# A change to a kernel

A Trainium2 kernel in raw Bass. Each change is traced through the code before it is run; then its result is given, and at the end why.

## The inputs

From the reference program:

~~~python
kernel_name = 'mk_metaformer_d1_conv_nchw128_r2_2fcd9e'
~~~

The reference program's inputs, by name, type and shape:

~~~text
x: float32 [4, 64, 32, 32]
L0_conv_offset_w: float32 [18, 64, 3, 3]
L0_conv_offset_b: float32 [18]
L0_conv_mask_w: float32 [9, 64, 3, 3]
L0_conv_mask_b: float32 [9]
L0_conv_weight: float32 [64, 64, 3, 3]
L0_conv_bn_gamma: float32 [64]
L0_conv_bn_beta: float32 [64]
L0_conv_bn_mean: float32 [64]
L0_conv_bn_var: float32 [64]
L0_ffn_sigma: float32 [16]
L0_ffn_phi: float32 [2048, 16]
L0_ffn_M_u: float32 [4, 3, 64, 64]
L0_ffn_M_phi_plus: float32 [4, 16, 64, 64]
L0_ffn_M_phi_minus: float32 [4, 16, 64, 64]
L0_ffn_log_weights: float32 [4]
L0_ffn_gumbel: float32 [4]
~~~

## The kernel

This version passes the check below. Parts that the changes do not touch are left out, as marked.

~~~python
import numpy as np
import concourse.bass as bass
from concourse import mybir
from contextlib import ExitStack
F32, F16, I32 = mybir.dt.float32, mybir.dt.float16, mybir.dt.int32
ALU, ACT, AX = mybir.AluOpType, mybir.ActivationFunctionType, mybir.AxisListType
P = 128
B, C, H, W = 4, 64, 32, 32
T = H * W
BP = B // 2
NJ = T // (2 * P)
NQ = BP * NJ
NR = 2 * NQ
BLK = 4
TAPS = 9
NOFF = 3 * TAPS
NCH = 32
ROW = 4 * C
SIDE = H + 1
PH, PW = H + 2, W + 2
K = 16
HALF = T // 2
BRANCHES = 4
HLEN = HALF + 2
HPAD = P + 2
HROW = HPAD + HALF + 2
START = 2
LN1_EPS, LN2_EPS, BN_EPS = 1e-6, 1e-5, 1e-5
U_SCALE = 32.0
PHI_SCALE = 256.0
# ... lines 31 to 36 stand in the diff
    with ctx:
        def sb(name, shape, dt=F32):
            return ctx.enter_context(nc.sbuf_tensor(name, shape, dt))
        def sem(name):
            return ctx.enter_context(nc.semaphore(name))
        def dram(name, shape, dt=F32):
            return nc.dram_tensor(name, shape, dt, kind="Internal").ap()
        def ap(a, offset, dims):
            return bass.AP(a.tensor, offset, dims)
# ... lines 46 to 54 stand in the diff
        ones = sb("ones", [K, P])
        off_bias = sb("off_bias", [P, NOFF])
        w_off_raw = sb("w_off_raw", [NOFF, C * TAPS])
        w_off_dup = sb("w_off_dup", [NOFF, TAPS, 2, C])
        w_off = sb("w_off", [P, TAPS, NCH])
        w_raw = sb("w_raw", [C, C * TAPS])
        w_scaled = sb("w_scaled", [C, TAPS * C])
        w_main = sb("w_main", [P, 5, C])
        bn_col = sb("bn_col", [C, 2])
        bn_row = sb("bn_row", [P, 4, C])
        x_both = sb("x_both", [P, 2 * BP * T])
        x_ch = x_both[:, 0:BP * T].rearrange("c (b t) -> c b t", b=BP)
        x_rev = x_both[:, BP * T:2 * BP * T].rearrange("c (b t) -> c b t", b=BP)
        x_tok = sb("x_tok", [P, NQ, 2, 2, C])
# ... lines 69 to 75 stand in the diff
        pos_i = sb("pos_i", [P, BLK, TAPS, 2], I32)
        corner = sb("corner", [P, BLK, TAPS, 2])
        frac = sb("frac", [P, BLK, TAPS, 2])
# ... lines 79 to 83 left out
        G = sb("G", [P, BLK, TAPS, ROW])
        V = sb("V", [P, 2, TAPS * C])
        n_store = sb("n_store", [P, NQ, 2, 2, C])
        vT = sb("vT", [P, 2, 5, P])
        expo = sb("expo", [P, 2, C])
        sil = sb("sil", [P, 2, C])
        cen = sb("cen", [P, 2, C])
        sq = sb("sq", [P, 2, C])
# ... lines 92 to 99 stand in the diff
        f_rows = sb("f_rows", [K, 2, 2, HROW], F16)
        f_diag = sb("f_diag", [K, K])
        sig = sb("sig", [P, 4, K])
        f_scale = sb("f_scale", [P, K])
        br = sb("br", [P, 10, BRANCHES])
        w_diag = sb("w_diag", [P, BRANCHES, 2, P])
        mu_raw = sb("mu_raw", [P, BRANCHES, 3 * C])
# ... lines 107 to 121 stand in the diff
            sem(n) for n in ("s_ident", "s_const", "s_woff", "s_w", "s_bn", "s_phi", "s_mats", "s_small"))
        zeroed, border_stored, padded_stored = sem("zeroed"), sem("border_stored"), [sem(f"padded_stored{i}") for i in range(BP)]
        table_stored = [sem(f"table_stored{i}") for i in range(BP)]
        x_reversed = sem("x_reversed")
        x_turned, x_copied, n_ready, n_turned, n_copied = (
            sem(n) for n in ("x_turned", "x_copied", "n_ready", "n_turned", "n_copied"))
        woff_ready, woff_turned, woff_copied = sem("woff_ready"), sem("woff_turned"), sem("woff_copied")
        w_ready, w_turned, w_copied = sem("w_ready"), sem("w_turned"), sem("w_copied")
# ... lines 130 to 136 stand in the diff
        idx_ready = sem("idx_ready")
        gathered = [sem(f"gathered{i}") for i in range(BLK)]
        v_ready = [sem(f"v_ready{i}") for i in range(2)]
        val_copied, y_done, y_exp, y_used, u_ready = (
            sem(n) for n in ("val_copied", "y_done", "y_exp", "y_used", "u_ready"))
        val_turned = sem("val_turned")
        u_turned, u_copied = sem("u_turned"), sem("u_copied")
        filt_loaded = [sem(f"filt_loaded{i}") for i in range(NSLOT)]
# ... lines 145 to 152 stand in the diff
        block = ctx.enter_context(nc.Block())
        @block.sync
        def _(sp):
            sp.dma_start(ident_swap[:], ident_in).then_inc(s_ident, 16)
            for bp in range(BP):
                sp.dma_start(x_ch[:, bp, :], ap(x, bp * 2 * C * T, [[T, P], [1, T]])).then_inc(s_x[bp], 16)
# ... lines 159 to 178 left out
            for bp in range(BP):
                sp.wait_ge(n_ready, bp + 1)
                for j in range(NJ):
                    for b2 in range(2):
                        b = 2 * bp + b2
                        dst = ap(padded, ((b * PH + 1 + H - 8 * (j + 1)) * PW + 1) * C, [[edge, 8], [2 * C, 16], [1, 2 * C]])
                        sp.dma_start(dst, n_store[:, 4 * bp + j, b2, :, :]).then_inc(padded_stored[bp], 16)
                sp.wait_ge(padded_stored[bp], 16 * 2 * NJ)
                for b in (2 * bp, 2 * bp + 1):
                    for cy in range(2):
# ... lines 189 to 217 stand in the diff
            pool.memset(zeros[:], 0.0).then_inc(zeroed, 1)
            pool.memset(n_pad[:], 0.0)
            pool.memset(w_off[:], 0.0).then_inc(zeroed, 1)
            pool.memset(uT[:, :, :, 0:1], 0.0).then_inc(zeroed, 1)
# ... lines 222 to 236 left out
        def _(dve):
# ... lines 238 to 242 left out
            def rsqrt(y, v, t):
                link(dve.tensor_scalar(t.bitcast(I32), v.bitcast(I32), 1, None, ALU.logical_shift_right))
                link(dve.tensor_scalar(y.bitcast(I32), t.bitcast(I32), -1.0, RSQRT_SEED, ALU.mult, ALU.add))
                for _ in range(3):
                    link(dve.scalar_tensor_tensor(t, y, -0.5, y, ALU.mult, ALU.mult))
                    link(dve.tensor_tensor(t, t, v, ALU.mult))
                    link(dve.scalar_tensor_tensor(y, t, 1.5, y, ALU.add, ALU.mult))
# ... lines 250 to 264 left out
            for bp in range(BP):
# ... lines 266 to 278 left out
                for p in range(2):
                    last = dve.tensor_copy(n_store[:, qs, :, 1 - p, :], n_tok[:, qs, p])
                last.then_inc(n_ready, 1)
            def offsets(bp):
# ... lines 283 to 289 stand in the diff
                m = mask[:, 4 * bp:4 * bp + 4].rearrange("s q k t -> s (q k t)")
                dve.wait_ge(mask_exp, bp + 1)
                link(dve.tensor_scalar(m, m, 1.0, None, ALU.add))
                link(dve.reciprocal(m, m))
            def positions(q, slot):
# ... lines 295 to 310 left out
                for cy in range(2):
                    dve.tensor_tensor(wts[:, slot, :, :, 2 * cy], my[:, cy], anti[:, :, :, 1], ALU.mult)
                    last = dve.tensor_tensor(wts[:, slot, :, :, 2 * cy + 1], my[:, cy], frac[:, :, :, 1], ALU.mult)
# ... lines 314 to 316 left out
            link(dve.tensor_reduce(br[:, 3, 0:1], br[:, 2, :], AX.X, ALU.max))
            dve.tensor_scalar(br[:, 4, :], br[:, 2, :], br[:, 3, 0:1], None, ALU.subtract).then_inc(br_ready, 1)
            for r in range(BRANCHES):
# ... lines 320 to 325 stand in the diff
            link(dve.tensor_reduce(br[:, 3, 3:4], br[:, 6, :], AX.X, ALU.max))
            link(dve.scalar_tensor_tensor(br[:, 7, :], br[:, 6, :], br[:, 3, 3:4], br[:, 8, :], ALU.is_ge, ALU.mult))
            link(dve.tensor_reduce(br[:, 3, 0:1], br[:, 7, :], AX.X, ALU.max))
# ... lines 329 to 331 left out
            for r in range(BRANCHES):
                for sign in range(2):
                    last = dve.tensor_scalar(w_diag[:, r, sign, :], ident, br[:, 9, r:r + 1], 1.0 - 2.0 * sign, ALU.mult, ALU.mult)
# ... lines 335 to 342 left out
            for par in range(2):
                row = f_rows[:, par, :, HPAD:HPAD + HALF]
                link(dve.tensor_scalar(row[:, 0, :], bank[par][0:K, :], f_max[:, 1:2], None, ALU.mult))
                last = dve.scalar_tensor_tensor(row[:, 1, :], bank[par][0:K, :], f_max[:, 1:2], row[:, 0, :], ALU.mult, ALU.subtract)
# ... lines 347 to 370 stand in the diff
            dve.scalar_tensor_tensor(f_scale[:], bank[4][:, 0:K], 1.0 / U_SCALE, sig[:, 3, :], ALU.mult, ALU.mult
                                     ).then_inc(f_scale_done, 1)
            offsets(1)
            masks(1)
            def weigh(q, slot, p, b2):
# ... lines 376 to 381 left out
                if b2 == 0:
                    dve.wait_ge(val_turned, START + 2 * q + p)
                dve.tensor_tensor(V[:, b2].rearrange("s (t c) -> s t c", c=C), G[:, k, :, 0:C], G[:, k, :, C:2 * C], ALU.add
                                  ).then_inc(v_ready[b2], 1)
            def finish(q, p):
# ... lines 387 to 394 stand in the diff
                dve.tensor_tensor(sil[:], y_ps.rearrange("s (b c) -> s b c", b=2), sil[:], ALU.mult).then_inc(y_used, 1)
                dve.wait_ge(y_used, START + r + 1)
                link(dve.tensor_tensor(x2, xs, sil[:], ALU.add))
                dve.sem_inc(dve_marks, 1)
                link(dve.tensor_reduce(st2[:, 0, :], x2, AX.X, ALU.add))
                link(dve.tensor_scalar(st2[:, 1, :], st2[:, 0, :], 1.0 / C, None, ALU.mult))
                link(dve.tensor_tensor(cen[:], x2, st2[:, 1, :].unsqueeze(2).broadcast_to([P, 2, C]), ALU.subtract))
                link(dve.tensor_tensor(sq[:], cen[:], cen[:], ALU.mult))
                link(dve.tensor_reduce(st2[:, 2, :], sq[:], AX.X, ALU.add))
# ... lines 404 to 413 stand in the diff
                for p in range(2):
                    weigh(q, slot, p, 0)
# ... lines 416 to 420 left out
                def link(ins, i=i, at0=at0):
                    steps[0] += 1
                    ins.then_inc(dve_step, 1)
                    dve.wait_ge(dve_step, steps[0] + per_loop * i)
# ... lines 425 to 432 left out
        def _(act):
# ... lines 434 to 438 left out
            for s in (u_copied, *conv_copied):
                act.sem_inc(s, START)
            for g in range(4):
                bp, jj = divmod(g, 2)
                act.wait_ge(x_turned, g + 1)
                act.copy(x_tok[:, 4 * bp + 2 * jj:4 * bp + 2 * jj + 2].rearrange("s q p b c -> s (q p b c)"),
                         bank[g][:]).then_inc(x_copied, 1)
# ... lines 446 to 462 stand in the diff
                    for p in range(2):
                        last = act.copy(n_pad[:, bp, 17 - 16 * jj:33 - 16 * jj, 2 - p:2 - p + W - 1:2],
                                        bank[2 * bp + jj][:, 256 * p:256 * p + 256].rearrange("c (y x) -> c y x", x=16))
                    last.then_inc(n_copied, 1)
            def lay_out_offsets(bp):
# ... lines 468 to 484 stand in the diff
            act.copy(w_main[0:C, 4, :], bank[6][0:C, 4 * C:5 * C]).then_inc(w_copied, 1)
            exp_masks(1)
# ... lines 487 to 493 stand in the diff
                act.wait_ge(val_turned, START + r + 1)
                for b2 in range(2):
                    act.copy(vT[:, b2, 0:4, :], val_ps[b2][:].rearrange("k (m s) -> k m s", m=4))
                act.copy(vT[0:C, :, 4, :], tail_ps[0:C, 0:256].rearrange("k (b s) -> k b s", b=2)).then_inc(val_copied, 1)
            def exp_y(r):
                act.wait_ge(y_done, r + 1)
                act.wait_ge(y_used, START + r)
                act.activation(expo[:], y_ps.rearrange("s (b c) -> s b c", b=2), ACT.Exp, scale=-1.0).then_inc(y_exp, 1)
            def copy_tokens(q, i):
                act.wait_ge(u_turned, START + 2 * q + i + 1)
                act.copy(uT[:, bass.ds(i, 1), q // NJ, 1 + P * (q % NJ):1 + P * (q % NJ) + P].rearrange("c o a -> c (o a)"),
                         val_ps[0][:, 0:P]).then_inc(u_copied, 1)
            act.wait_ge(f_scale_done, 1)
            with act.Fori(0, 2) as i:
# ... lines 508 to 540 stand in the diff
                pe.sem_inc(s, START)
            pe.wait_ge(s_ident, 16)
            for g in range(4):
                bp, jj = divmod(g, 2)
                if jj == 0:
                    pe.wait_ge(x_reversed, bp + 1)
                for j2 in range(2):
                    for p in range(2):
                        t = T - 255 - 256 * (2 * jj + j2) - p
                        last = pe.transpose(bank[g][:, P * (2 * j2 + p):P * (2 * j2 + p) + P], x_rev[:, bp, t:t + 255:2], ident)
                last.then_inc(x_turned, 1)
            pe.wait_ge(woff_ready, 1)
            for t in range(TAPS):
# ... lines 554 to 559 stand in the diff
                for jj in range(2):
                    for j2 in range(2):
                        for p in range(2):
                            last = pe.transpose(bank[2 * bp + jj][:, 256 * p + P * (1 - j2):256 * p + P * (1 - j2) + P],
                                                n_tok[:, 4 * bp + 2 * jj + j2, p].rearrange("s b c -> s (b c)"), ident)
                    last.then_inc(n_turned, 1)
            def convolve_offsets(bp):
# ... lines 567 to 582 stand in the diff
                if bp:
                    pe.wait_ge(off_copied, bp)
                for b2 in range(2):
                    for j2 in range(2):
# ... lines 587 to 604 stand in the diff
            pe.wait_ge(w_ready, 2)
            for m in range(5):
# ... lines 607 to 612 stand in the diff
            pe.wait_ge(s_mats, 16 * 6 * BRANCHES)
            for r in range(BRANCHES):
                for par in range(2):
                    if r:
                        pe.wait_ge(mats_ready, 2 * r - 1 + par)
# ... lines 618 to 625 left out
            def turn_values(r):
                for b2 in range(2):
                    pe.wait_ge(v_ready[b2], START + r + 1)
                pe.wait_ge(y_used, START + r)
                pe.wait_ge(u_copied, START + r)
                for b2 in range(2):
                    for m in range(4):
                        pe.transpose(val_ps[b2][:, P * m:P * m + P], V[:, b2, P * m:P * m + P], ident)
                    last = pe.transpose(tail_ps[0:C, P * b2:P * b2 + P], V[:, b2, 4 * P:4 * P + C], ident)
                last.then_inc(val_turned, 1)
            def convolve_values(r):
                pe.wait_ge(val_copied, r + 1)
                for b2 in range(2):
                    for m in range(5):
                        rows = min(P, (TAPS - 2 * m) * C + 1)
                        last = pe.matmul(y_ps[:, C * b2:C * b2 + C], vT[0:rows, b2, m, :], w_main[0:rows, m, :],
                                         start=(m == 0), stop=(m == 4))
                last.then_inc(y_done, 1)
            def turn_tokens(r):
                pe.wait_ge(u_ready, r + 1)
                pe.matmul(val_ps[0][:, 0:P], u_tok[:], swap, start=True, stop=True).then_inc(u_turned, 1)
            pe.wait_ge(w_copied, 1)
            pe.wait_ge(f_scale_done, 1)
            pe.wait_ge(zeroed, 3)
            with pe.Fori(0, 2) as i:
# ... lines 651 to 727 stand in the diff
_INS = ['x', 'L0_conv_offset_w', 'L0_conv_offset_b', 'L0_conv_mask_w', 'L0_conv_mask_b', 'L0_conv_weight',
        'L0_conv_bn_gamma', 'L0_conv_bn_beta', 'L0_conv_bn_mean', 'L0_conv_bn_var', 'L0_ffn_sigma', 'L0_ffn_phi',
        'L0_ffn_M_u', 'L0_ffn_M_phi_plus', 'L0_ffn_M_phi_minus', 'L0_ffn_log_weights', 'L0_ffn_gumbel']
def constants():
    s = P - 1 - np.arange(P)
    grid = np.zeros((P, 2 * NJ, NOFF), np.float32)
    for j in range(NJ):
        for p in range(2):
            for t in range(TAPS):
# ... lines 737 to 743 stand in the diff
    from concourse import mybir as _mybir
    from concourse.bass_utils import run_bass_kernel_spmd as _run
# ... lines 746 to 755 left out
~~~

## The check

Each version is built for the chip and then run in the instruction-level simulator with its race detector on. The run must end, and the outputs must be finite and agree with the reference within bounds. A version can fail by a data race, a semaphore race, a deadlock, NaN or inf, wrong values, a read of memory that it has not written, or a refusal by the build. The simulator fills memory that was never written with NaN and refuses most reads of bytes that still belong to an earlier tile. The race detector takes semaphore waits and drains, with what follows from them, as order. Queue order serves between TensorE's matmuls and transposes, except in the row-tile case below; on another engine it does not order a compute instruction's write after an earlier compute instruction's read, whatever the distance. It also counts as data races, when nothing orders them, two engines on one PSUM bank and 32-partition quadrant, reads included; two matmuls from different row tiles of one tiling mode into one bank and quadrant; and two Pool instructions in which different Q7 cores both read or both write the same 16 partitions, the cores being counted from each operand's start partition. A wait on an engine's compute instruction covers its earlier compute instructions. Most reads of SBUF or PSUM bytes last written under another tensor's name are refused, padding included.

## Change 1, to the kernel above

~~~diff
--- before.py
+++ after.py
@@ -31,6 +31,10 @@
 NSLOT = 4
 SEGS = [(0, HALF // 8), (HALF // 8, HALF // 4), (HALF // 4, HALF // 2), (HALF // 2, HALF)]
 RSQRT_SEED = float(0x5F3759DF)
+TAP_HALVES = (range(0, 5), range(5, 9))
+NCOL = P + 1
+WARM_UP = 6
+PASSES = [(n, tuple(range(n % NJ + 1))) for n in range(NQ - 1)] + [(NQ - 1, tuple(range(NJ - 1))), (NQ - 1, (NJ - 1,))]
 def metaformer_kernel(nc, x, offset_w, offset_b, mask_w, mask_b, weight, gamma, beta, mean, var,
                       sigma, phi, m_u, m_plus, m_minus, log_weights, gumbel, ident_in, grid_in, first_row_in, out):
     ctx = ExitStack()
@@ -46,9 +50,10 @@
         padded = dram("padded", [B, PH, PW, C])
         table = dram("corner_table", [B * SIDE * SIDE, ROW])
         hankel = dram("filter_rows", [K, 4, HROW], F16)
-        mix_d = dram("mix_matrices", [K, C, 4, 2, C])
-        ident_swap = sb("ident_swap", [P, 2, P])
+        mix_d = dram("mix_matrices", [K, C, 4, 3, C])
+        ident_swap = sb("ident_swap", [P, 3, P])
         ident, swap = ident_swap[:, 0, :], ident_swap[:, 1, :]
+        fold = ident_swap[:, 2, 0:C]
         grid = sb("grid", [P, 8, NOFF])
         first_row = sb("first_row", [P, NQ * BLK])
         zeros = sb("zeros", [P, PW * C // 16])
@@ -69,7 +74,7 @@
         n_tok = sb("n_tok", [P, NQ, 2, 2, C])
         n_pad = sb("n_pad", [P, BP, PH, PW])
         stat = sb("stat", [P, 6, 16])
-        off_ch = sb("off_ch", [2 * NCH, 2, 512])
+        off_ch = sb("off_ch", [P, 2, 512])
         offs = sb("offs", [P, NQ, BLK, NOFF])
         mask = sb("mask", [P, NQ, BLK, TAPS])
         pos = sb("pos", [P, BLK, TAPS, 2])
@@ -92,8 +97,8 @@
         st2 = sb("st2", [P, 6, 2])
         x2_tok = sb("x2_tok", [P, NR, 2, C])
         u_tok = sb("u_tok", [P, 2 * C])
-        u_hi = sb("u_hi", [P, NR, 2 * C], F16)
-        u_lo = sb("u_lo", [P, NR, 2 * C], F16)
+        u_hi = sb("u_hi", [P, NQ, 2, 2, C], F16)
+        u_lo = sb("u_lo", [P, NQ, 2, 2, C], F16)
         uT = sb("uT", [P, 2, BP, 1 + HALF])
         phi_sb = sb("phi_sb", [P, NJ, 2, K])
         f_max = sb("f_max", [K, 4])
@@ -107,15 +112,14 @@
         mu = sb("mu", [P, 4, 3, C])
         ring = sb("ring", [P, NSLOT * 2 * HLEN])
         ring_h = ring[:].bitcast(F16).rearrange("s (n p h c) -> s n p h c", n=NSLOT, p=2, h=2)
-        ring_m = sb("ring_m", [P, NSLOT, 2, 2, C])
+        ring_m = sb("ring_m", [P, NSLOT, 2 * 3 * C])
         u_conv = sb("u_conv", [P, 2, 2, 2, P])
-        o_raw = sb("o_raw", [P, 2, P])
-        o_sb = sb("o_sb", [C, 2, 2 * P])
+        o_sb = sb("o_sb", [P, 2, 2 * P])
         m_raw = ring[:, 0:BRANCHES * 2 * 8 * C].rearrange("d (r m k e) -> d r m k e", r=BRANCHES, m=2, k=8)
-        m_out = x_both[:].rearrange("d (k s p e) -> d k s p e", k=8, s=4, p=2)
+        m_out = x_both[:, 0:2 * 8 * 3 * C].rearrange("d (n k p e) -> d n k p e", n=2, k=8, p=3)
         bank = [ctx.enter_context(nc.psum_tensor(f"bank{i}", [P, 512], F32)) for i in range(8)]
         conv_ps, acc_ps = bank[0:2], bank[2:4]
-        val_ps, tail_ps, odd_ps = bank[4:6], bank[6], bank[7]
+        val_ps, tail_ps, off_ps = bank[4:6], bank[6], bank[7]
         y_ps = tail_ps[:, 256:256 + 2 * C]
         s_x = [sem(f"s_x{i}") for i in range(BP)]
         s_ident, s_const, s_woff, s_w, s_bn, s_phi, s_mats, s_small = (
@@ -130,7 +134,7 @@
         phi_turned, f_rows_ready, f_rows_stored = sem("phi_turned"), sem("f_rows_ready"), sem("f_rows_stored")
         diag_ready, f_scale_ready, f_scale_done = sem("diag_ready"), sem("f_scale_ready"), sem("f_scale_done")
         w_diag_ready, mats_summed = sem("w_diag_ready"), sem("mats_summed")
-        mats_ready, mats_stored, mu_ready = sem("mats_ready"), sem("mats_stored"), sem("mu_ready")
+        mats_ready, mats_stored, mu_ready = sem("mats_ready"), [sem(f"mats_stored{i}") for i in range(2)], sem("mu_ready")
         off_done, off_laid, off_turned, off_copied, mask_exp = (
             sem(n) for n in ("off_done", "off_laid", "off_turned", "off_copied", "mask_exp"))
         br_ready, br_exp = sem("br_ready"), sem("br_exp")
@@ -145,8 +149,7 @@
         filt_used = [sem(f"filt_used{i}") for i in range(NSLOT)]
         conv_done = [sem(f"conv_done{i}") for i in range(2)]
         conv_copied = [sem(f"conv_copied{i}") for i in range(2)]
-        out_raw, odd_done, out_copied, out_stored = (
-            sem(n) for n in ("out_raw", "odd_done", "out_copied", "out_stored"))
+        out_copied, out_stored = sem("out_copied"), [sem(f"out_stored{i}") for i in range(2)]
         dve_step = sem("dve_step")
         pool_marks, pe_marks, dve_marks, act_marks = (sem(f"{n}_marks") for n in ("pool", "pe", "dve", "act"))
         N_SMALL = 3
@@ -189,29 +192,39 @@
                         sp.dma_start(ap(table, b * SIDE * SIDE * ROW + cy * 2 * C, [[SIDE * ROW, SIDE], [ROW, SIDE], [1, 2 * C]]),
                                      ap(padded, (b * PH + cy) * edge, [[edge, SIDE], [C, SIDE], [1, 2 * C]])
                                      ).then_inc(table_stored[bp], 16)
+            for i, m in enumerate((m_plus, m_minus)):
+                for kh in range(2):
+                    for r in range(BRANCHES):
+                        sp.dma_start(m_raw[C * kh:C * kh + C, r, i, :, :],
+                                      ap(m, (r * K + 8 * kh) * C * C, [[C, C], [C * C, 8], [1, C]])).then_inc(s_mats, 16)
+            for half in range(2):
+                for r in range(BRANCHES):
+                    sp.dma_start(mu_raw[C * half:C * half + C, r, :],
+                                  ap(m_u, r * 3 * C * C, [[C, C], [C * C, 3], [1, C]])).then_inc(s_mats, 16)
             sp.wait_ge(f_rows_ready, 1)
             sp.dma_start(ap(hankel, 0, [[4 * HROW, K], [1, 4 * HROW]]), f_rows[:].rearrange("k p h c -> k (p h c)")
                          ).then_inc(f_rows_stored, 16)
-            sp.wait_ge(mats_ready, 8)
-            for kh in range(2):
-                sp.dma_start(ap(mix_d, 8 * kh * C * 8 * C, [[8 * C, C], [C * 8 * C, 8], [1, 8 * C]]),
-                             m_out[C * kh:C * kh + C, :, :, :, :]).then_inc(mats_stored, 16)
+            for r in range(BRANCHES):
+                sp.wait_ge(mats_ready, 2 * (r + 1))
+                for kh in range(2):
+                    sp.dma_start(ap(mix_d, 8 * kh * C * 12 * C + (3 - r) * 3 * C, [[12 * C, C], [C * 12 * C, 8], [1, 3 * C]]),
+                                 m_out[C * kh:C * kh + C, r % 2].rearrange("d k p e -> d k (p e)")).then_inc(mats_stored[r % 2], 16)
             sp.wait_ge(f_rows_stored, 16)
-            sp.wait_ge(mats_stored, 32)
-            for n in range(NQ):
-                j = n % NJ
-                ncol = 2 + P * (j + 1)
-                seg0, nseg = unit_ranges(j)
+            for stored in mats_stored:
+                sp.wait_ge(stored, 32 * BRANCHES // 2)
+            for m, (n, j2s) in enumerate(PASSES):
+                ncol = 2 + P * (n % NJ - j2s[0] + 1)
+                seg0, nseg = unit_ranges(n % NJ)
                 with sp.Fori(0, 2) as i:
                     for kk in range(8):
                         slot = kk % NSLOT
-                        sp.wait_ge(filt_used[slot], START + 4 * n + 2 * i + kk // NSLOT)
+                        sp.wait_ge(filt_used[slot], START + 4 * m + 2 * i + kk // NSLOT)
                         k = 8 * i + kk
                         sp.dma_start(ring_h[:, slot].rearrange("s p h c -> s (p h) c")[:, :, 0:ncol],
                                      ap(hankel, k * 4 * HROW + HPAD - 2 - (P - 1), [[1, P], [HROW, 4], [1, ncol]])
                                      ).then_inc(filt_loaded[slot], 16)
-                        sp.dma_start(ring_m[:, slot, 0:nseg, :, :],
-                                     ap(mix_d, k * C * 8 * C + seg0 * 2 * C, [[0, 2], [8 * C, C], [1, nseg * 2 * C]])
+                        sp.dma_start(ring_m[:, slot, 0:(3 * nseg - 1) * C],
+                                     ap(mix_d, k * C * 12 * C + seg0 * 3 * C, [[C, 2], [12 * C, C], [1, (3 * nseg - 1) * C]])
                                      ).then_inc(filt_loaded[slot], 16)
         @block.gpsimd
         def _(pool):
@@ -283,7 +296,7 @@
                 dve.wait_ge(off_turned, bp + 1)
                 for b2 in range(2):
                     dst = offs[:, 4 * bp:4 * bp + 4, b2::2, :].rearrange("s (g j) p n -> s g (j p) n", g=2)
-                    src = odd_ps[:, 256 * b2:256 * b2 + 256].rearrange("s (m g n) -> s g m n", m=4, g=2)
+                    src = off_ps[:, 256 * b2:256 * b2 + 256].rearrange("s (m g n) -> s g m n", m=4, g=2)
                     last = dve.tensor_tensor(dst, grid[:].rearrange("s (g m) n -> s g m n", g=2), src[:, :, :, 0:NOFF], ALU.subtract)
                 last.then_inc(off_copied, 1)
             def masks(bp):
@@ -320,6 +333,24 @@
                 dve.memset(br[:, 8, r:r + 1], float(BRANCHES - r))
             rsqrt(sig[:, 1, :], sig[:, 0, :], sig[:, 2, :])
             link(dve.tensor_tensor(sig[:, 1, :], sig[:, 1, :], sig[:, 0, :], ALU.mult))
+            offsets(0)
+            masks(0)
+            positions(0, 0)
+            dve.wait_ge(s_w, 16)
+            dve.wait_ge(s_bn, 16 * 6)
+            bn = bn_row[C:C + 1]
+            tmp = expo[C:C + 1]
+            link(dve.tensor_scalar(bn_col[:, 1:2], bn_col[:, 1:2], BN_EPS, None, ALU.add))
+            rsqrt(st2[0:C, 0, 0:1], bn_col[:, 1:2], st2[0:C, 1, 0:1])
+            link(dve.tensor_tensor(bn_col[:, 0:1], bn_col[:, 0:1], st2[0:C, 0, 0:1], ALU.mult))
+            dve.tensor_scalar(w_scaled[:].rearrange("o (t c) -> o t c", t=TAPS),
+                              w_raw[:].rearrange("o (c t) -> o t c", t=TAPS), bn_col[:, 0:1], None, ALU.mult
+                              ).then_inc(w_ready, 1)
+            link(dve.tensor_scalar(bn[:, 3, :], bn[:, 3, :], BN_EPS, None, ALU.add))
+            rsqrt(tmp[:, 0, :], bn[:, 3, :], tmp[:, 1, :])
+            link(dve.tensor_tensor(bn[:, 0, :], bn[:, 0, :], tmp[:, 0, :], ALU.mult))
+            link(dve.tensor_tensor(bn[:, 2, :], bn[:, 2, :], bn[:, 0, :], ALU.mult))
+            dve.tensor_tensor(w_main[C:C + 1, 4, :], bn[:, 1, :], bn[:, 2, :], ALU.subtract).then_inc(w_ready, 1)
             dve.wait_ge(br_exp, 1)
             link(dve.reciprocal(br[:, 3, 2:3], br[:, 3, 1:2]))
             link(dve.tensor_scalar(br[:, 6, :], br[:, 5, :], br[:, 3, 2:3], None, ALU.mult))
@@ -347,24 +378,6 @@
             last.then_inc(f_rows_ready, 1)
             link(dve.reciprocal(f_max[:, 2:3], f_max[:, 1:2]))
             dve.tensor_scalar(f_diag[:], ident[0:K, 0:K], f_max[:, 2:3], None, ALU.mult).then_inc(diag_ready, 1)
-            offsets(0)
-            masks(0)
-            positions(0, 0)
-            dve.wait_ge(s_w, 16)
-            dve.wait_ge(s_bn, 16 * 6)
-            bn = bn_row[C:C + 1]
-            tmp = expo[C:C + 1]
-            link(dve.tensor_scalar(bn_col[:, 1:2], bn_col[:, 1:2], BN_EPS, None, ALU.add))
-            rsqrt(st2[0:C, 0, 0:1], bn_col[:, 1:2], st2[0:C, 1, 0:1])
-            link(dve.tensor_tensor(bn_col[:, 0:1], bn_col[:, 0:1], st2[0:C, 0, 0:1], ALU.mult))
-            dve.tensor_scalar(w_scaled[:].rearrange("o (t c) -> o t c", t=TAPS),
-                              w_raw[:].rearrange("o (c t) -> o t c", t=TAPS), bn_col[:, 0:1], None, ALU.mult
-                              ).then_inc(w_ready, 1)
-            link(dve.tensor_scalar(bn[:, 3, :], bn[:, 3, :], BN_EPS, None, ALU.add))
-            rsqrt(tmp[:, 0, :], bn[:, 3, :], tmp[:, 1, :])
-            link(dve.tensor_tensor(bn[:, 0, :], bn[:, 0, :], tmp[:, 0, :], ALU.mult))
-            link(dve.tensor_tensor(bn[:, 2, :], bn[:, 2, :], bn[:, 0, :], ALU.mult))
-            dve.tensor_tensor(w_main[C:C + 1, 4, :], bn[:, 1, :], bn[:, 2, :], ALU.subtract).then_inc(w_ready, 1)
             rsqrt(sig[:, 3, :], sig[:, 1, :], sig[:, 2, :])
             link(dve.tensor_tensor(sig[:, 3, :], sig[:, 3, :], sig[:, 1, :], ALU.mult))
             dve.wait_ge(f_scale_ready, 1)
@@ -387,8 +400,9 @@
                 r = 2 * q + p
                 xs = x_tok[:, bass.ds(q, 1), p].rearrange("s o b c -> s (o b) c")
                 x2 = x2_tok[:, bass.ds(r, 1)].rearrange("s o b c -> s (o b) c")
-                hi = u_hi[:, bass.ds(r, 1)].rearrange("s o c -> s (o c)")
-                lo = u_lo[:, bass.ds(r, 1)].rearrange("s o c -> s (o c)")
+                hi = u_hi[:, bass.ds(q, 1), :, p].rearrange("s o b c -> s (o b) c")
+                lo = u_lo[:, bass.ds(q, 1), :, p].rearrange("s o b c -> s (o b) c")
+                u = u_tok[:].rearrange("s (b c) -> s b c", b=2)
                 dve.wait_ge(y_exp, r + 1)
                 link(dve.tensor_scalar(expo[:], expo[:], 1.0, None, ALU.add))
                 link(dve.reciprocal(sil[:], expo[:]))
@@ -404,10 +418,10 @@
                 link(dve.tensor_scalar(st2[:, 3, :], st2[:, 2, :], 1.0 / C, LN2_EPS, ALU.mult, ALU.add))
                 rsqrt(st2[:, 4, :], st2[:, 3, :], st2[:, 5, :])
                 dve.wait_ge(u_turned, START + r)
-                link(dve.tensor_tensor(u_tok[:].rearrange("s (b c) -> s b c", b=2), cen[:],
+                link(dve.tensor_tensor(u, cen[:],
                                        st2[:, 4, :].unsqueeze(2).broadcast_to([P, 2, C]), ALU.mult))
-                link(dve.tensor_scalar(hi, u_tok[:], U_SCALE, None, ALU.mult))
-                dve.scalar_tensor_tensor(lo, u_tok[:], U_SCALE, hi, ALU.mult, ALU.subtract).then_inc(u_ready, 1)
+                link(dve.tensor_scalar(hi, u, U_SCALE, None, ALU.mult))
+                dve.scalar_tensor_tensor(lo, u, U_SCALE, hi, ALU.mult, ALU.subtract).then_inc(u_ready, 1)
             def step(q, slot, last=False):
                 if not last:
                     positions(q + 1, 1 - slot)
@@ -446,17 +460,6 @@
             act.wait_ge(woff_turned, 1)
             act.wait_ge(zeroed, 2)
             act.copy(w_off[:, :, 0:NOFF], bank[6][:, 0:TAPS * NOFF].rearrange("c (t n) -> c t n", t=TAPS)).then_inc(woff_copied, 1)
-            for i, m in enumerate((m_plus, m_minus)):
-                for kh in range(2):
-                    for r in range(BRANCHES):
-                        act.dma_start(m_raw[C * kh:C * kh + C, r, i, :, :],
-                                      ap(m, (r * K + 8 * kh) * C * C, [[C, C], [C * C, 8], [1, C]])).then_inc(s_mats, 16)
-            for half in range(2):
-                for r in range(BRANCHES):
-                    act.dma_start(mu_raw[C * half:C * half + C, r, :],
-                                  ap(m_u, r * 3 * C * C, [[C, C], [C * C, 3], [1, C]])).then_inc(s_mats, 16)
-            act.wait_ge(br_ready, 1)
-            act.activation(br[:, 5, :], br[:, 4, :], ACT.Exp, accum_out=br[:, 3, 1:2]).then_inc(br_exp, 1)
             def lay_out_normalised(bp):
                 for jj in range(2):
                     act.wait_ge(n_turned, 2 * bp + jj + 1)
@@ -468,17 +471,19 @@
                 act.wait_ge(off_done, bp + 1)
                 if bp:
                     act.wait_ge(off_turned, bp)
-                act.copy(off_ch[:, 0, :], val_ps[0][0:2 * NCH, :])
-                act.copy(off_ch[:, 1, :], val_ps[1][0:2 * NCH, :]).then_inc(off_laid, 1)
+                act.copy(off_ch[:, 0, :], val_ps[0][:])
+                act.copy(off_ch[:, 1, :], val_ps[1][:]).then_inc(off_laid, 1)
             def exp_masks(bp):
                 act.wait_ge(off_copied, bp + 1)
                 qs = slice(4 * bp, 4 * bp + 4)
                 act.activation(mask[:, qs].rearrange("s q k t -> s (q k) t"),
                                offs[:, qs].rearrange("s q k n -> s (q k) n")[:, :, 2 * TAPS:NOFF], ACT.Exp).then_inc(mask_exp, 1)
             lay_out_normalised(0)
+            act.wait_ge(br_ready, 1)
+            act.activation(br[:, 5, :], br[:, 4, :], ACT.Exp, accum_out=br[:, 3, 1:2]).then_inc(br_exp, 1)
             lay_out_offsets(0)
+            exp_masks(0)
             lay_out_normalised(1)
-            exp_masks(0)
             lay_out_offsets(1)
             act.wait_ge(w_turned, 1)
             act.copy(w_main[:, 0:4, :], bank[6][:, 0:4 * C].rearrange("k (t o) -> k t o", t=4))
@@ -487,7 +492,12 @@
             for r in range(BRANCHES):
                 for par in range(2):
                     act.wait_ge(mats_summed, 3 * r + par + 1)
-                    act.copy(m_out[:, :, 3 - r, par, :], bank[par][:].rearrange("d (k e) -> d k e", k=8)).then_inc(mats_ready, 1)
+                    if par == 0 and r >= 2:
+                        act.wait_ge(mats_stored[r % 2], 32)
+                    sums = bank[par][:].rearrange("d (k e) -> d k e", k=8)
+                    if par == 0:
+                        act.copy(m_out[:, r % 2, :, 2, :], sums)
+                    act.copy(m_out[:, r % 2, :, par, :], sums).then_inc(mats_ready, 1)
                 act.wait_ge(mats_summed, 3 * r + 3)
                 act.copy(mu[:, 3 - r].rearrange("d i e -> d (i e)"), bank[2][:, 0:3 * C]).then_inc(mu_ready, 1)
             def copy_values(r):
@@ -508,33 +518,40 @@
                 copy_values(i)
                 exp_y(i)
                 copy_tokens(0, i)
-            for n in range(NQ):
-                with act.Fori(0, 2) as i:
-                    actions = {}
-                    if n + 1 < NQ:
-                        actions = {VALUES_AT: lambda: copy_values(2 * n + 2 + i), Y_AT: lambda: exp_y(2 * n + 2 + i),
-                                   TOKENS_AT: lambda: copy_tokens(n + 1, i)}
+            def copy_products(m, kk, i):
+                for b2 in range(2):
+                    act.wait_ge(conv_done[b2], 16 * m + 8 * i + kk + 1)
+                    act.sem_inc(act_marks, 1)
+                    for src in range(2):
+                        half = slice(C * src, C * src + C)
+                        c = conv_ps[b2][half, :]
+                        first, stride = ((1, NCOL), (NCOL, 1 - NCOL))[src]
+                        c = bass.AP(c.tensor, c.offset + first, [c.ap[0], [stride, 2], [1, P]])
+                        last = act.activation(u_conv[half, kk % 2, b2], c, ACT.Copy, scale=f_scale[half, bass.ds(8 * i + kk, 1)])
+                    last.then_inc(conv_copied[b2], 1)
+            for m, (n, j2s) in enumerate(PASSES):
+                def half_pass(i):
+                    r = hosted(m, i)
                     for kk in range(8):
-                        act.wait_ge(conv_done[kk % 2], 8 * n + 4 * i + kk // 2 + 1)
-                        act.sem_inc(act_marks, 1)
-                        act.activation(u_conv[:, kk % 2].rearrange("c t p a -> c (t p a)"), conv_ps[kk % 2][:], ACT.Copy,
-                                       scale=f_scale[:, bass.ds(8 * i + kk, 1)]).then_inc(conv_copied[kk % 2], 1)
-                        if kk in actions:
-                            actions[kk]()
-                act.wait_ge(filt_used[NSLOT - 1], START + 4 * (n + 1))
-                act.copy(o_raw[:, 0, :], acc_ps[0][:, 0:P])
-                act.copy(o_raw[:, 1, :], acc_ps[1][:, 0:P]).then_inc(out_raw, 1)
-                if n:
-                    act.wait_ge(out_stored, 16 * n)
-                o = o_sb[:].rearrange("e b (a p) -> e b a p", p=2)
-                act.wait_ge(out_raw, n + 1)
-                act.copy(o[:, :, :, 0], o_raw[0:C])
-                act.wait_ge(odd_done, n + 1)
-                act.copy(o[:, :, :, 1], odd_ps[0:C, 0:2 * P].rearrange("e (b a) -> e b a", b=2)).then_inc(out_copied, 1)
-                act.wait_ge(out_copied, n + 1)
-                act.dma_start(ap(out, (n // NJ) * 2 * C * T + 2 * P * (n % NJ), [[T, C], [C * T, 2], [1, 2 * P]]),
-                              o_sb[:]).then_inc(out_stored, 16)
-            act.wait_ge(out_stored, 16 * NQ)
+                        copy_products(m, kk, i)
+                        if r is not None and kk == VALUES_AT:
+                            copy_values(r)
+                        if r is not None and kk == Y_AT:
+                            exp_y(r)
+                        if r is not None and kk == TOKENS_AT:
+                            copy_tokens(n + 1 if m < NQ - 2 else NQ - 1, r % 2 if isinstance(r, int) else i)
+                run_halves(act, m, half_pass)
+                if j2s[-1] == n % NJ:
+                    act.wait_ge(filt_used[NSLOT - 1], START + 4 * (m + 1))
+                    if n >= 2:
+                        act.wait_ge(out_stored[n % 2], 16 * (n // 2))
+                    act.copy(o_sb[:, n % 2, :].rearrange("e (a p) -> e p a", p=2),
+                             acc_ps[n % 2][:, 0:2 * P].rearrange("e (p a) -> e p a", p=2)).then_inc(out_copied, 1)
+                    act.wait_ge(out_copied, n + 1)
+                    act.dma_start(ap(out, (n // NJ) * 2 * C * T + 2 * P * (n % NJ), [[T, P], [1, 2 * P]]),
+                                  o_sb[:, n % 2, :]).then_inc(out_stored[n % 2], 16)
+            for stored in out_stored:
+                act.wait_ge(stored, 16 * NQ // 2)
         @block.tensor
         def _(pe):
             for s in (val_turned, u_turned, *filt_used):
@@ -554,6 +571,8 @@
                 last = pe.transpose(bank[6][:, NOFF * t:NOFF * t + NOFF], w_off_dup[:, t].rearrange("o h c -> o (h c)"),
                                     ident[0:NOFF, 0:NOFF])
             last.then_inc(woff_turned, 1)
+            for _ in range(WARM_UP):
+                pe.matmul(off_ps[:], ident, x_ch[:, 0, 0:512], start=True, stop=True)
             def turn_normalised(bp):
                 pe.wait_ge(n_ready, bp + 1)
                 pe.wait_ge(x_copied, 2 * (bp + 1))
@@ -567,16 +586,22 @@
                 if bp:
                     pe.wait_ge(off_laid, bp)
                 pe.wait_ge(n_copied, 2 * (bp + 1))
-                for t in range(TAPS):
-                    dy, dx = divmod(t, 3)
-                    for jj in range(2):
-                        for b2 in range(2):
-                            half = slice(C * b2, C * b2 + C)
-                            y0, x0 = 18 - 16 * jj - dy, 2 - dx
-                            a = n_pad[half, bp, y0:y0 + 16, x0:x0 + W - 1:2]
-                            a = bass.AP(a.tensor, a.offset, [a.ap[0], [1, 2], *a.ap[1:]])
-                            last = pe.matmul(val_ps[b2][NCH * jj:NCH * jj + NCH, :], w_off[half, t, :], a,
-                                             start=(t == 0), stop=(t == TAPS - 1))
+                pe.wait_ge(woff_copied, 1)
+                for t in range(len(TAP_HALVES[0])):
+                    for b2 in range(2):
+                        for tg in range(2):
+                            if t == len(TAP_HALVES[tg]):
+                                continue
+                            tap = TAP_HALVES[tg][t]
+                            dy, dx = divmod(tap, 3)
+                            for jj in range(2):
+                                half = slice(C * b2, C * b2 + C)
+                                y0, x0 = 18 - 16 * jj - dy, 2 - dx
+                                a = n_pad[half, bp, y0:y0 + 16, x0:x0 + W - 1:2]
+                                a = bass.AP(a.tensor, a.offset, [a.ap[0], [1, 2], *a.ap[1:]])
+                                group = NCH * (2 * tg + jj)
+                                last = pe.matmul(val_ps[b2][group:group + NCH, :], w_off[half, tap, :], a,
+                                                 start=(t == 0), stop=(tap == TAP_HALVES[tg][-1]))
                 last.then_inc(off_done, 1)
             def turn_offsets(bp):
                 pe.wait_ge(off_laid, bp + 1)
@@ -587,18 +612,11 @@
                         for p in range(2):
                             col = 64 * (4 * b2 + 2 * j2 + p)
                             src = 256 * (1 - p) + P * (1 - j2)
-                            last = pe.transpose(odd_ps[:, col:col + 64], off_ch[:, b2, src:src + P], ident[0:64, 0:64])
+                            last = pe.matmul(off_ps[:, col:col + 64], off_ch[:, b2, src:src + P], fold, start=True, stop=True)
                 last.then_inc(off_turned, 1)
             turn_normalised(0)
-            pe.wait_ge(woff_copied, 1)
             convolve_offsets(0)
             turn_offsets(0)
-            pe.wait_ge(s_phi, 16)
-            pe.wait_ge(n_copied, 2)
-            for par in range(2):
-                for j in range(NJ):
-                    last = pe.transpose(bank[par][0:K, P * j:P * j + P], phi_sb[:, j, par, :], ident)
-            last.then_inc(phi_turned, 1)
             turn_normalised(1)
             convolve_offsets(1)
             turn_offsets(1)
@@ -607,6 +625,11 @@
                 rows = min(P, (TAPS - 2 * m) * C)
                 last = pe.transpose(bank[6][0:rows, C * m:C * m + C], w_scaled[:, P * m:P * m + rows], ident[0:C, 0:C])
             last.then_inc(w_turned, 1)
+            pe.wait_ge(s_phi, 16)
+            for par in range(2):
+                for j in range(NJ):
+                    last = pe.transpose(bank[par][0:K, P * j:P * j + P], phi_sb[:, j, par, :], ident)
+            last.then_inc(phi_turned, 1)
             pe.wait_ge(diag_ready, 1)
             pe.matmul(val_ps[0][:, 0:K], ones[:], f_diag[:], start=True, stop=True).then_inc(f_scale_ready, 1)
             pe.wait_ge(w_diag_ready, 1)
@@ -651,77 +674,83 @@
                 turn_values(i)
                 convolve_values(i)
                 turn_tokens(i)
-            for n in range(NQ):
+            for m, (n, j2s) in enumerate(PASSES):
                 bp, j = divmod(n, NJ)
                 seg0, nseg = unit_ranges(j)
+                acc = acc_ps[n % 2]
+                opens, closes = j2s[0] == 0, j2s[-1] == j
                 ranges = [(s, max(SEGS[s][0], P * j) - P * j, min(SEGS[s][1], P * j + P) - P * j)
                           for s in range(seg0, seg0 + nseg)]
                 def convolve(kk, i):
                     slot = kk % NSLOT
-                    pe.wait_ge(filt_loaded[slot], 32 * (4 * n + 2 * i + kk // NSLOT + 1))
-                    pe.wait_ge(conv_copied[kk % 2], START + 8 * n + 4 * i + kk // 2)
-                    for src in range(2):
-                        dst = conv_ps[kk % 2][:, P * src:P * src + P]
-                        dst = bass.AP(dst.tensor, dst.offset, [dst.ap[0], [P * (3 - 2 * src), 2], [1, P]])
-                        for j2 in range(j + 1):
-                            c0 = 2 + P * (j - j2)
+                    pe.wait_ge(filt_loaded[slot], 32 * (4 * m + 2 * i + kk // NSLOT + 1))
+                    for b2 in range(2):
+                        pe.wait_ge(conv_copied[b2], START + 16 * m + 8 * i + kk)
+                        for j2 in j2s:
+                            c0 = 1 + P * (j - j2)
                             for e, (u, part) in enumerate(((u_hi, 0), (u_hi, 1), (u_lo, 0))):
-                                h = ring_h[:, slot, 0, part, c0:c0 + P]
-                                h = bass.AP(h.tensor, h.offset, [h.ap[0], [2 * HLEN - src, 2], [1, P]])
-                                last = pe.matmul(dst, u[:, 2 * (NJ * bp + j2) + src, :], h,
-                                                 start=(j2 == 0 and e == 0), stop=(j2 == j and e == 2))
-                    last.then_inc(conv_done[kk % 2], 1)
+                                h = ring_h[:, slot, :, part, c0:c0 + NCOL]
+                                last = pe.matmul(conv_ps[b2][:, 0:2 * NCOL].rearrange("c (t a) -> c t a", t=2),
+                                                 u[:, NJ * bp + j2, b2].rearrange("s p c -> s (p c)"), h,
+                                                 start=(j2 == j2s[0] and e == 0), stop=(j2 == j2s[-1] and e == 2))
+                        last.then_inc(conv_done[b2], 1)
                 def mix(kk, i):
                     slot = kk % NSLOT
-                    pe.wait_ge(conv_copied[kk % 2], START + 8 * n + 4 * i + kk // 2 + 1)
+                    for b2 in range(2):
+                        pe.wait_ge(conv_copied[b2], START + 16 * m + 8 * i + kk + 1)
                     pe.sem_inc(pe_marks, 1)
-                    for par in range(2):
-                        for s, a0, a1 in ranges:
-                            for p in range(2):
-                                for b2 in range(2):
-                                    half = slice(C * b2, C * b2 + C)
-                                    last = pe.matmul(acc_ps[b2][C * p:C * p + C, a0:a1], ring_m[half, slot, s - seg0, par, :],
-                                                     u_conv[half, kk % 2, par, p, a0:a1], start=False, stop=False,
-                                                     skip_group_check=True)
-                    last.then_inc(filt_used[slot], 1)
-                if n:
-                    pe.wait_ge(out_raw, n)
-                    if n >= 2:
-                        pe.wait_ge(out_copied, n - 1)
-                    pe.matmul(odd_ps[0:C, 0:2 * P], ident[:, C:P], o_raw[:].rearrange("e b a -> e (b a)"),
-                              start=True, stop=True).then_inc(odd_done, 1)
-                pe.wait_ge(u_copied, START + 2 * n + 2)
-                for p in range(2):
-                    for b2 in range(2):
-                        pe.matmul(acc_ps[b2][C * p:C * p + C, 0:P], x2_tok[:, 2 * n + p, b2, :], swap,
-                                  start=True, stop=False, skip_group_check=True)
-                for lag in range(3):
+                    start = not closes and kk == 0 and isinstance(i, int) and i == 0
                     for s, a0, a1 in ranges:
                         for p in range(2):
-                            src, shift = (p - lag) % 2, (p - lag) // 2
-                            a = 1 + P * j + shift
+                            for b2 in range(2):
+                                first = ((s - seg0) * 3 + p) * C
+                                last = pe.matmul(acc[C * b2:C * b2 + C, P * p + a0:P * p + a1], ring_m[:, slot, first:first + C],
+                                                 u_conv[:, kk % 2, b2, p, a0:a1], start=start and p == 0, stop=False,
+                                                 skip_group_check=True)
+                    last.then_inc(filt_used[slot], 1)
+                if opens and n >= 2:
+                    pe.wait_ge(out_copied, n - 1)
+                if closes:
+                    pe.wait_ge(u_copied, START + 2 * n + 2)
+                    for p in range(2):
+                        pe.matmul(acc[:, P * p:P * p + P], x2_tok[:, 2 * n + p].rearrange("s b c -> s (b c)"), swap,
+                                  start=opens and p == 0, stop=False, skip_group_check=True)
+                    for lag in range(3):
+                        (src, shift), (src1, shift1) = [((p - lag) % 2, (p - lag) // 2) for p in range(2)]
+                        for s, a0, a1 in ranges:
                             for b2 in range(2):
                                 half = slice(C * b2, C * b2 + C)
-                                pe.matmul(acc_ps[b2][C * p:C * p + C, a0:a1], mu[half, s, lag, :],
-                                          uT[half, src, bp, a + a0:a + a1], start=False, stop=False, skip_group_check=True)
-                with pe.Fori(0, 2) as i:
-                    actions = {}
-                    if n + 1 < NQ:
-                        actions = {VALUES_AT: lambda: turn_values(2 * n + 2 + i), Y_AT: lambda: convolve_values(2 * n + 2 + i),
-                                   TOKENS_AT: lambda: turn_tokens(2 * n + 2 + i)}
+                                u = uT[half, src, bp, 1 + P * j + shift + a0:1 + P * j + shift + a1]
+                                u = bass.AP(u.tensor, u.offset, [u.ap[0], [(src1 - src) * BP * (1 + HALF) + shift1 - shift, 2], u.ap[-1]])
+                                pe.matmul(acc[half, 0:2 * P].rearrange("e (p a) -> e p a", p=2)[:, :, a0:a1], mu[half, s, lag, :], u,
+                                          start=False, stop=False, skip_group_check=True)
+                def half_pass(i):
+                    r = hosted(m, i)
                     for kk in range(8):
                         convolve(kk, i)
                         if kk:
                             mix(kk - 1, i)
-                        if kk in actions:
-                            actions[kk]()
+                        if r is not None and kk == VALUES_AT:
+                            turn_values(r)
+                        if r is not None and kk == Y_AT:
+                            convolve_values(r)
+                        if r is not None and kk == TOKENS_AT:
+                            turn_tokens(r)
                     mix(7, i)
-            pe.wait_ge(out_raw, NQ)
-            pe.wait_ge(out_copied, NQ - 1)
-            pe.matmul(odd_ps[0:C, 0:2 * P], ident[:, C:P], o_raw[:].rearrange("e b a -> e (b a)"),
-                      start=True, stop=True).then_inc(odd_done, 1)
+                run_halves(pe, m, half_pass)
 LINKS_PER_STEP = 61
 VALUES_AT, Y_AT, TOKENS_AT = 1, 3, 7
+def hosted(m, i):
+    if m < NQ - 2:
+        return 2 * m + 2 + i
+    return {(NQ - 2, 1): NR - 2, (NQ - 1, 0): NR - 1}.get((m, i))
+def run_halves(engine, m, body):
+    if m < NQ - 2:
+        with engine.Fori(0, 2) as i:
+            body(i)
+    else:
+        for i in range(2):
+            body(i)
 def unit_ranges(j):
     hit = [s for s, (a, b) in enumerate(SEGS) if a < P * (j + 1) and b > P * j]
     return hit[0], len(hit)
@@ -737,7 +766,7 @@
                 grid[:, 2 * j + p, 2 * t] = H + 1 - (8 * j + s // 16 + t // 3)
                 grid[:, 2 * j + p, 2 * t + 1] = W + 1 - (2 * (s % 16) + p + t % 3)
     first = np.array([(2 * (q // NJ) + k % 2) * SIDE * SIDE for q in range(NQ) for k in range(BLK)], np.float32)
-    return {"ident": np.stack([np.eye(P), np.eye(P)[::-1]], 1).astype(np.float32), "grid": grid, "first_row": np.tile(first, (P, 1))}
+    return {"ident": np.stack([np.eye(P), np.eye(P)[::-1], np.tile(np.eye(C), (2, 2))], 1).astype(np.float32), "grid": grid, "first_row": np.tile(first, (P, 1))}
 def kernel(**inputs):
     import numpy as _np
     import concourse.bacc as _bacc
~~~

### Trace

1. Hunks in order.
 - Constants TAP_HALVES, NCOL = 129, WARM_UP and PASSES (NQ = 8, so nine passes; n = 7 is split into j2 0..2 and j2 3).
 - mix_d has 3 blocks per segment, and ident_swap a third plane, `fold`.
 - off_ch has 128 rows; u_hi and u_lo become (q, b, p, c).
 - ring_m is 384 columns per slot; o_raw goes; o_sb is [P, 2, 256]; m_out is two slots of x_both.
 - bank 7 is renamed off_ps; mats_stored and out_stored become pairs; out_raw and odd_done go.
 - SP takes the m and mu loads, per-r mix stores and pass loops.
 - DVE moves offsets(0), masks(0), positions(0, 0) and weight folding ahead of f_rows.
 - ACT moves the branch Exp, copies three blocks, copies products per batch, and writes whole outputs.
 - PE gains warm-up matmuls, tap halves and `fold`; phi moves later; convolve, mix and mu are reshaped. `hosted` and `run_halves` are new.

2. Warm-up. `pe.matmul(off_ps[:], ident, x_ch[:, 0, 0:512]...)` follows PE's `wait_ge(x_reversed, bp + 1)` for both bp. The line producing x_rev is left out; its semaphore counts by 1, so an engine made it, apparently from x_ch. Bank 7 has no printed user before turn_offsets, which is later on the same PE queue. m_out later overwrites x_ch only after mats_summed, a later PE instruction.

3. Offsets. Groups sit at partitions 32*(2*tg+jj): 0, 32, 64, 96. Could row tiles collide? Row half b2 writes only val_ps[b2], so each bank sees one row tile. Each quadrant gets start at t == 0 and stop at tap 4 or 8. The last issued matmul is t=4, tg=0, b2=1, jj=1, and it carries off_done. All 128 rows are written, since w_off is zero-padded to 32 columns. `fold` is eye(64) stacked twice, so out[s, n] = row n + row n+64, which adds the two tap halves.

4. Start-up order. Does the move make a cycle? DVE posts br_ready, then offsets(0) waits off_turned. ACT: lay_out_normalised(0), branch Exp (br_ready is met), lay_out_offsets(0), exp_masks(0) needing off_copied 1, which DVE posts before waiting mask_exp. PE proceeds to turn_normalised(1), served by ACT after exp_masks(0). w_ready comes after masks(0); then phi, which DVE needs later. offsets(1) on DVE follows f_scale_done, and PE has by then run turn_offsets(1). No cycle. The waits for s_const and the issuers of s_w and s_bn are left out.

5. Removed waits. Phi writes banks 0 and 1 without its own `n_copied` wait, but convolve_offsets waits `n_copied, 2` and then 4 earlier on the queue. `woff_copied` moved inside convolve_offsets, which precedes every w_off read and the bank 6 reuse.

6. Mix stores. For r=2 ACT waits `mats_stored[0]` >= 32, exactly the two DMAs of r=0; r=3 uses slot 1. SP reaches those stores after f_rows_ready, which precedes the diag_ready that PE needs before the sums, so ACT is not stuck. The extra block-2 copy precedes the par 0 copy carrying mats_ready, and PE's wait for bank 0 covers it. SP ends with 64 on each: four DMAs of 16. m_raw lies in ring (4096 of 4112 columns) and is overwritten only after those waits. s_mats is 16 + 8 = 24 DMAs, which equals 6*4.

7. ring_m. A segment holds E, O, E. The DMA step `[C, 2]` starts the upper half one block later. At p=0 the lower half reads E and the upper O; at p=1, O and E. nseg is 2, 1, 1, 1 for j 0..3, so at most 320 of 384 columns; the last read ends at (3*nseg-1)*C. For seg 3 the DRAM end is 9C + C + 2C = 12C, inside the row.

8. Convolve. Stationary (p c) has 128 columns, moving 2 x 129 = 258 fp32 outputs, within one bank. c0 + NCOL = 130 + P*(j-j2) <= ncol; j=3, j2=0 gives 514 = HLEN, and pass 8 gives 130. Column 1 is zero shift. ACT, src 0: first 1, stride 129 (t0 to p0, t1 to p1). src 1: first 129, stride -128 (t1 shifted by one to p0, t0 to p1). That agrees with the E/O pairing. Is a negative step legal? The Trainium skill's SBUF page reports VectorE reads with a backward step; it says nothing of ScalarE or TensorE with one. Both new APs stay inside their tensors, and the instruction fields are elementwise steps.

9. Single-buffered conv banks. With g = 16m+8i+kk, PE waits conv_copied[b2] at 2+g, ACT waits conv_done[b2] at g+1. First trip: 2 from START. For g=1 PE needs 3, the copy of g=0. Last: g=143 needs 145. The mats copies out of banks 0 and 1 are ordered before g=0 through filt_loaded, SP's mats_stored and mats_ready. For u_conv[kk%2], convolve(kk+2) is issued after mix(kk), and its conv_done gates ACT's overwrite.

10. Accumulators. Does p=0's start destroy p=1? The x2 matmul with start clears the bank's bits on all rows; p=1 then overwrites clear bits, as the skill's PSUM page describes, and everything later adds. Pass 7 has no x2: mix(0, 0) starts at p == 0 for each b2, clearing partitions 0-63 and 64-127 separately; p=1 follows with clear bits. Pass 8 uses start False and adds. mu's row half b2 writes only partition half b2, so no quadrant has two row tiles. Strides for lags 0, 1, 2 are 1026, -1025, 1026, matching (src, shift) pairs; at j=0 shift -1 lands on the zeroed column 0.

11. Bank reuse. n >= 2 waits out_copied n-1, so bank n%2 was read. ACT copies after `filt_used[3]` reaches 2+4(m+1), the last mix. Between passes 7 and 8 ACT skips the copy since j2s[-1] is 2. Bank 2's earlier mu sums are read by ACT before the tokens that pass 0 awaits. o_sb slot: n=2 waits out_stored[0] >= 16; the end waits 64 each, four stores.

12. Hosted work. Passes 0..5 carry r = 2..13; pass 6 i=1 r=14; pass 7 i=0 r=15. Pass 6 needs u_copied 16, that is r up to 13. Pass 8 needs 18, met in pass 7. PE and ACT host at the same kk; each conv wait at kk needs copies ACT makes before blocking on hosted items. copy_tokens gets (7, 0) and (7, 1). No cycle.

13. Space grows about 1.5 KiB per partition (ring_m +2048, ident +512, o_raw -1024); the total cannot be formed, as lines are left out. Finish keeps its link count, so 61 still fits.

14. No fault is found in the printed lines. The riskiest new access is the start-less p=1 write in pass 7 onto old bits; `start=start and p == 0` for both b2 before p=1 closes it. The forecast is a pass, with residual risk in negative steps and the unseen wrapper and constant waits.

Verdict before the run: it passes the check (chance of passing: 84 in 100).

### Result

The version passed the check.

## Why change 1 passed

A near version failed with a semaphore race:

~~~text
SemaphoreRace: Activation (I-3750) waits for semaphore $137 mats_stored >= 32, which can be met by SP (I-132) (incremented it to 16), SP (I-133) (incremented it to 32) and also by SP (I-135) (incremented it to 48), SP (I-136) (incremented it to 64): on hardware the wait may pass after either.
~~~

From that version to this one (the hunks that bear on the fault; 2 others are left out):

~~~diff
--- before.py
+++ after.py
@@ -135,5 +135,5 @@
         diag_ready, f_scale_ready, f_scale_done = sem("diag_ready"), sem("f_scale_ready"), sem("f_scale_done")
         w_diag_ready, mats_summed = sem("w_diag_ready"), sem("mats_summed")
-        mats_ready, mats_stored, mu_ready = sem("mats_ready"), sem("mats_stored"), sem("mu_ready")
+        mats_ready, mats_stored, mu_ready = sem("mats_ready"), [sem(f"mats_stored{i}") for i in range(2)], sem("mu_ready")
         off_done, off_laid, off_turned, off_copied, mask_exp = (
             sem(n) for n in ("off_done", "off_laid", "off_turned", "off_copied", "mask_exp"))
@@ -150,5 +150,5 @@
         conv_done = [sem(f"conv_done{i}") for i in range(2)]
         conv_copied = [sem(f"conv_copied{i}") for i in range(2)]
-        out_copied, out_stored = sem("out_copied"), sem("out_stored")
+        out_copied, out_stored = sem("out_copied"), [sem(f"out_stored{i}") for i in range(2)]
         dve_step = sem("dve_step")
         pool_marks, pe_marks, dve_marks, act_marks = (sem(f"{n}_marks") for n in ("pool", "pe", "dve", "act"))
@@ -209,7 +209,8 @@
                 for kh in range(2):
                     sp.dma_start(ap(mix_d, 8 * kh * C * 12 * C + (3 - r) * 3 * C, [[12 * C, C], [C * 12 * C, 8], [1, 3 * C]]),
-                                 m_out[C * kh:C * kh + C, r % 2].rearrange("d k p e -> d k (p e)")).then_inc(mats_stored, 16)
+                                 m_out[C * kh:C * kh + C, r % 2].rearrange("d k p e -> d k (p e)")).then_inc(mats_stored[r % 2], 16)
             sp.wait_ge(f_rows_stored, 16)
-            sp.wait_ge(mats_stored, 32 * BRANCHES)
+            for stored in mats_stored:
+                sp.wait_ge(stored, 32 * BRANCHES // 2)
             for m, (n, j2s) in enumerate(PASSES):
                 ncol = 2 + P * (n % NJ - j2s[0] + 1)
@@ -493,5 +494,5 @@
                     act.wait_ge(mats_summed, 3 * r + par + 1)
                     if par == 0 and r >= 2:
-                        act.wait_ge(mats_stored, 32 * (r - 1))
+                        act.wait_ge(mats_stored[r % 2], 32)
                     sums = bank[par][:].rearrange("d (k e) -> d k e", k=8)
                     if par == 0:
@@ -544,11 +545,12 @@
                     act.wait_ge(filt_used[NSLOT - 1], START + 4 * (m + 1))
                     if n >= 2:
-                        act.wait_ge(out_stored, 16 * (n - 1))
+                        act.wait_ge(out_stored[n % 2], 16 * (n // 2))
                     act.copy(o_sb[:, n % 2, :].rearrange("e (a p) -> e p a", p=2),
                              acc_ps[n % 2][:, 0:2 * P].rearrange("e (p a) -> e p a", p=2)).then_inc(out_copied, 1)
                     act.wait_ge(out_copied, n + 1)
                     act.dma_start(ap(out, (n // NJ) * 2 * C * T + 2 * P * (n % NJ), [[T, P], [1, 2 * P]]),
-                                  o_sb[:, n % 2, :]).then_inc(out_stored, 16)
-            act.wait_ge(out_stored, 16 * NQ)
+                                  o_sb[:, n % 2, :]).then_inc(out_stored[n % 2], 16)
+            for stored in out_stored:
+                act.wait_ge(stored, 16 * NQ // 2)
         @block.tensor
         def _(pe):
~~~

The easiest place to break is reuse of `m_out` slot `r % 2`. ACT refills slot 0 for r=2 while SP's r=0 and r=1 stores may both be in flight. The near version put all stores on one `mats_stored` and waited `32 * (r - 1)`, which is 32 at r=2. Its message shows that 32 can be met by I-132 and I-133, and also by I-135 and I-136, likely the stores of r=0 and r=1. A count of 32 therefore did not show that slot 0 had been read out.

Now `.then_inc(mats_stored[r % 2], 16)` splits the counts, and `act.wait_ge(mats_stored[r % 2], 32)` can be met only by r=0's two stores. Those of r=2 need `mats_ready` 6, which ACT posts after this wait. SP's final wait is 64 on each, from four stores.

`out_stored` had the same shape: at n=2 a wait for 16 with stores 0 and 1 both possibly outstanding; that pair was never reported (not run). With `out_stored[n % 2]`, store 0 alone reaches 16.

The message shows that the wait can be met by either pair, and the Trainium skill's DMA page gives the advice for it: one semaphore per in-flight slot, not one per stream.

The trace in hindsight. Step 6 decided it: "exactly the two DMAs of r=0", recounted as 2 × 16 = 32 on `mats_stored[0]`. Step 11 closes the twin: n=2 waits 16, and four stores reach 64. Neither step says why a single counter would fail, and step 14 names an accumulator access as the riskiest, while the reported near fault was the store semaphore. Steps 2, 4 and 13 rested partly on left-out lines: the writer of `x_rev`, the issuers of `s_w` and `s_bn`, and the space total. The pass settles for the checker the doubt of step 8 about negative steps and the open space total of step 13; it settles neither negative steps nor anything else on the chip.

To carry over. When a change double-buffers a DMA source, check whether the wait before reusing a slot counts only that slot's stores: with two slots' stores in flight on one semaphore, a count equal to the older pair does not show that the older pair finished.
